# A change to a kernel

A Trainium2 kernel in raw Bass. Each change is traced through the code before it is run; then its result is given, and at the end why.

## The inputs

The reference program's inputs, by name, type and shape:

~~~text
x: float32 [16, 64, 128]
ctx_1024: float32 [16, 64, 128]
mask_1x1xSxS2_ik0: int32 [1, 1, 64, 64]
g_xattn: float32 [4]
g_ffn: float32 [4]
L0_xattn_w_q: float32 [128, 128]
L0_xattn_b_q: float32 [128]
L0_xattn_w_k: float32 [128, 128]
L0_xattn_b_k: float32 [128]
L0_xattn_w_v: float32 [128, 128]
L0_xattn_b_v: float32 [128]
L0_xattn_w_o: float32 [128, 128]
L0_xattn_b_o: float32 [128]
L0_ffn_gate_w: float32 [8, 128]
L0_ffn_gate_up_proj: float32 [8, 128, 256]
L0_ffn_down_proj: float32 [8, 128, 128]
L1_xattn_w_q: float32 [128, 128]
L1_xattn_b_q: float32 [128]
L1_xattn_w_k: float32 [128, 128]
L1_xattn_b_k: float32 [128]
L1_xattn_w_v: float32 [128, 128]
L1_xattn_b_v: float32 [128]
L1_xattn_w_o: float32 [128, 128]
L1_xattn_b_o: float32 [128]
L1_ffn_W_qkv: float32 [128, 384]
L1_ffn_b_qkv: float32 [384]
L1_ffn_W_gate: float32 [128, 8]
L1_ffn_b_gate: float32 [8]
L1_ffn_W_experts: float32 [8, 128, 128]
L1_ffn_b_experts: float32 [8, 128]
L2_xattn_W_proj: float32 [128, 128]
L2_xattn_b_proj: float32 [128]
L2_ffn_router_w1: float32 [128, 128]
L2_ffn_router_w2: float32 [128, 16]
L2_ffn_w1: float32 [16, 128, 256]
L2_ffn_w2: float32 [16, 128, 256]
L2_ffn_w3: float32 [16, 256, 128]
L3_ffn_norm_scale: float32 [128]
L3_ffn_gate_w: float32 [128, 8]
L3_ffn_gate_b: float32 [8]
L3_ffn_mlp1_w: float32 [8, 128, 512]
L3_ffn_mlp1_b: float32 [8, 512]
L3_ffn_mlp2_w: float32 [8, 256, 128]
L3_ffn_mlp2_b: float32 [8, 128]
~~~

## The kernel

This version passes the check below. Parts that the changes do not touch are left out, as marked.

~~~python
from contextlib import ExitStack
import numpy as np
import concourse.bass as bass
from concourse import mybir
ALU = mybir.AluOpType
ACT = mybir.ActivationFunctionType
AX = mybir.AxisListType.X
F32 = mybir.dt.float32
F32R = mybir.dt.float32r
BF16 = mybir.dt.bfloat16
I32 = mybir.dt.int32
P = 128
B, S, D = 16, 64, 128
# ... lines 14 to 27 left out
FFN_E = (8, 16, 8)
FFN_C = (1, 2, 2)
FFN_LN = (1, 5, 7)
UP_DMA = (1, 2, 1)
FFN_SPLITS = (2, 2, 1)
SPLIT_UP_AT = (0, 1, 2)
# ... lines 34 to 82 left out
def ffn_states():
    out, pairs, experts, dmas, splits = [], 0, 0, 0, 0
    for f in range(3):
        out.append((pairs, experts, dmas, splits))
        pairs += 2 * FFN_E[f] * FFN_C[f]
        experts += FFN_E[f]
        dmas += 16 * UP_DMA[f] * FFN_E[f] // 2
        splits += FFN_SPLITS[f] * FFN_E[f]
    return out
def run_experts(eng, f, body):
    body(0, True, False)
    with eng.Fori(1, FFN_E[f] // 2 - 1) as e:
        body(e, False, False)
    body(FFN_E[f] // 2 - 1, False, True)
# ... lines 97 to 103 left out
def run_tiles(eng, calls, tile_step, before_loop=None, while_draining=None):
# ... lines 105 to 111 left out
    for tau in range(NT, NT + DRAIN):
        tile_step(tau, len(calls) - 1, False)
        if while_draining:
            while_draining(tau - NT)
def after(eng, sem, value):
    if not (isinstance(value, int) and value <= 0):
        eng.wait_ge(sem, value)
def build(nc, a, comb_dram, out):
    with ExitStack() as ctx:
        def sb(name, shape, dt=F32):
            return ctx.enter_context(nc.sbuf_tensor(name, shape, dt))
        def sem(name):
            return ctx.enter_context(nc.semaphore(name))
# ... lines 125 to 157 left out
        be = by_expert[:, D:3 * D].rearrange("e (l d) -> e l d", l=2)
# ... lines 159 to 196 left out
        w_up = sb("w_up", [P, 2, 512])
        w_dn = sb("w_dn", [P, 2, 2, D])
        xT_hi = sb("xT_hi", [P, T], F32R)
        xT_lo = sb("xT_lo", [P, T], F32R)
        w_up_hi = sb("w_up_hi", [P, 2, 512], F32R)
        w_up_lo = sb("w_up_lo", [P, 2, 512], F32R)
        w_dn_hi = sb("w_dn_hi", [P, 2, 2, D], F32R)
        w_dn_lo = sb("w_dn_lo", [P, 2, 2, D], F32R)
# ... lines 205 to 227 left out
        ld_const, ld_x, ld_ctx, ld_w, ld_small, ld_late, ld_dup = (sem(n) for n in (
            "const_loaded", "x_loaded", "ctx_loaded", "proj_loaded", "small_loaded", "late_loaded", "dup_loaded"))
        k1_psum, k1_ready = sem("L1_keys_psum"), sem("L1_keys_ready")
        dve_done, pool_done, act_done = sem("dve_step_done"), sem("pool_step_done"), sem("act_step_done")
        gates_ready, consts_set, v_cleared = sem("gates_ready"), sem("consts_set"), sem("v_blocks_cleared")
        ctxT_psum, ctxT_ready = sem("ctxT_psum"), sem("ctxT_ready")
        wT_psum, wT_ready = sem("wT_psum"), sem("wT_ready")
        wo_psum, wo_ready = sem("wo_psum"), sem("wo_ready")
        rb_psum, rb_ready = sem("rot_bias_psum"), sem("rot_bias_ready")
        mask_ready, ro_psum, q_scale_ready = sem("mask_ready"), sem("row_open_psum"), sem("q_scale_ready")
        gw_psum, gw_ready = sem("gate_w_psum"), sem("gate_w_ready")
        b1_psum, b1_ready = sem("b1_psum"), sem("b1_ready")
        proj_psum, proj_ready = sem("proj_psum"), sem("proj_ready")
        v_psum, v_ready = sem("v_psum"), sem("v_ready")
        mv_ready, rstd_ready, xn_ready = sem("mv_ready"), sem("rstd_ready"), sem("xn_ready")
        xT_psum, xT_ready = sem("xT_psum"), sem("xT_ready")
        blocks_ready, scores_done, max_ready, shift_ready = (sem(n) for n in (
            "blocks_ready", "scores_done", "max_ready", "shift_ready"))
        exp_done, pT_psum, pT_ready, pv_done = (sem(n) for n in ("exp_done", "pT_psum", "pT_ready", "pv_done"))
        inv_ready, on_ready, oT_psum, oT_ready, y_psum, x_added = (sem(n) for n in (
            "inv_ready", "on_ready", "oT_psum", "oT_ready", "y_psum", "x_added"))
        logit_psum, comb_ready = sem("logit_psum"), sem("comb_ready")
        combT_psum, combT_ready, be_psum, be_added = (sem(n) for n in (
            "combT_psum", "combT_ready", "be_psum", "be_added"))
        e1_psum, e1_added = sem("expert1_psum"), sem("expert1_added")
# ... lines 253 to 259 stand in the diff
        glu_ready, sigmoid_ready, gated_ready, over_ready, lin_ready, plain_ready = (sem(n) for n in (
            "glu_ready", "sigmoid_ready", "gated_ready", "over_ready", "lin_ready", "plain_product_ready"))
        outT_ready, out_psum, out_added = sem("outT_ready"), sem("out_psum"), sem("out_added")
        logits_read = sem("logits_read")
        r1_psum, r1_ready, r2_psum, r2_ready, r2T_psum, rsel_ready = (sem(n) for n in (
            "r1_psum", "r1_ready", "r2_psum", "r2_ready", "r2T_psum", "rsel_ready"))
        s3_psum, s3_ready, p3_ready, p3T_psum, p3T_ready, o3_psum = (sem(n) for n in (
            "s3_psum", "s3_ready", "p3_ready", "p3T_psum", "p3T_ready", "o3_psum"))
        dve_to_act, act_to_dve = sem("shifted_logits_ready"), sem("exp_logits_ready")
        wo_split = sem("wo_split")
        eps_added, stats_ready = sem("eps_added"), sem("stats_ready")
        v3_ready = sem("context_values_ready")
        x_final, stored = sem("x_final"), sem("stored")
        block = ctx.enter_context(nc.Block())
        def tok(ap, p=P):
            return ap.rearrange("b s d -> (b s) d").rearrange("(t p) d -> p t d", p=p)
        @block.sync
        def _(sp):
            sp.dma_start(x_tok[:, :, :], tok(a["x"])).then_inc(ld_x, 16)
            sp.dma_start(ctx_tok[:, :, 0:D], tok(a["ctx_1024"])).then_inc(ld_ctx, 16)
            sp.dma_start(w_raw[:, :, :], a["projections"]).then_inc(ld_w, 16)
            sp.dma_start(we1[:, :, :], a["L1_ffn_W_experts"].rearrange("e d f -> d e f")).then_inc(ld_late, 16)
            for half in range(2):
                sp.dma_start(ctx_dup[half * S:(half + 1) * S, :, :],
                             a["ctx_1024"].rearrange("b s d -> s b d")).then_inc(ld_dup, 16)
            states = ffn_states()
            for f in range(3):
# ... lines 287 to 293 stand in the diff
                        sp.dma_start(dn[:, 0, :], a["L0_ffn_down_proj"][e, :, :]).then_inc(dn_loaded[slot], 16)
                    if f == 1:
                        sp.dma_start(up[:, 0:256], a["L2_ffn_w1"][e, :, :]).then_inc(up_loaded[slot], 16)
                        sp.dma_start(up[:, 256:512], a["L2_ffn_w2"][e, :, :]).then_inc(up_loaded[slot], 16)
                        sp.dma_start(dn, a["L2_ffn_w3"][e, :, :].rearrange("(c p) d -> p c d", p=P))\
                            .then_inc(dn_loaded[slot], 16)
                    if f == 2:
                        sp.dma_start(up, a["L3_ffn_mlp1_w"][e, :, :]).then_inc(up_loaded[slot], 16)
                        after(sp, down_psum, pair0 + per * (e - 1))
                        sp.dma_start(dn, a["L3_ffn_mlp2_w"][e, :, :].rearrange("(c p) d -> p c d", p=P))\
                            .then_inc(dn_loaded[slot], 16)
                def spread(e, slot):
# ... lines 306 to 312 stand in the diff
                    sp.wait_ge(rsel_ready, 1)
                    sp.dma_start(comb_dram[f].rearrange("e (t r) -> (e t) r", t=NT),
                                 rsel[:, :, :].rearrange("p f s -> p (f s)")).then_inc(comb_stored, 16)
                else:
                    sp.wait_ge(combT_ready, (1, 0, 3)[f])
                    sp.dma_start(comb_dram[f], combT[:, :]).then_inc(comb_stored, 16)
                sp.wait_ge(comb_stored, 16 * (f + 1))
                after(sp, hid_ready, pair0)
                spread(0, 0)
                spread(1, 1)
                with sp.Fori(1, FFN_E[f] // 2) as ep:
                    for slot in range(2):
                        load(2 * ep + slot, slot)
                        spread(2 * ep + slot, slot)
            sp.wait_ge(x_final, 1)
            sp.dma_start(tok(out), x_tok[:, :, :]).then_inc(stored, 16)
            sp.wait_ge(stored, 16)
        @block.tensor
        def _(pe):
            def mm(o, l, r, start=True, stop=True):
                return nc.tensor.matmul(o, l, r, start=start, stop=stop)
            def transposes_of_x(n, src, half):
# ... lines 335 to 370 left out
            def project(w, src, half):
                n = count[0]
                after(pe, proj_ready, n - 3)
# ... lines 374 to 376 left out
            def values(w, src, groups):
                for g in groups:
                    n = vcount[0]
                    after(pe, v_ready, n - 1)
# ... lines 381 to 406 left out
            def mha(*calls, while_draining=None):
# ... lines 408 to 411 left out
                def step(tau, s, i, steady):
                    u = 1 - s
                    at = place(calls, i, 2 * tau + s, B, steady)
                    if at:
                        m, b, g = at
                        pe.wait_ge(blocks_ready, 2 * g + 2)
                        after(pe, shift_ready, g - 1)
# ... lines 419 to 423 left out
                    if at:
                        m, b, g = at
                        pe.wait_ge(exp_done, g + 1)
                        after(pe, pT_ready, g)
# ... lines 428 to 432 left out
                    if at:
                        m, b, g = at
                        pe.wait_ge(pT_ready, g + 1)
                        after(pe, on_ready, g - 1)
# ... lines 437 to 441 left out
                    if at:
                        m, b, g = at
                        pe.wait_ge(on_ready, g + 1)
                        after(pe, oT_ready, g)
                        nc.tensor.transpose(bank[6][:, u * P:(u + 1) * P], o_norm[:, u, :, :, :], ident)\
                            .then_inc(oT_psum, 1)
                def tile_step(tau, i, steady):
# ... lines 449 to 451 left out
                    if at:
                        m, t, g = at
                        pe.wait_ge(oT_ready, 2 * g + 2)
                        after(pe, x_added, g)
# ... lines 456 to 458 left out
                    if at:
# ... lines 460 to 462 left out
                        after(pe, xT_ready, NT * n + t)
                        nc.tensor.transpose(bank[3][:, 0:P], xn_slot[:, :], ident).then_inc(xT_psum, 1)
                run_tiles(pe, calls, tile_step, while_draining=while_draining)
# ... lines 466 to 475 left out
                    router(i, gate_w[:, i, :], range(4) if k == 0 else (3 + k,))
                return hook
            def router_hidden(half):
                pe.wait_ge(xT_ready, NT * 5 + 4 * half + 4)
                mm(bank[half][:, :], rw1[:, :], xT[:, half * HALF:(half + 1) * HALF]).then_inc(r1_psum, 1)
            def early_hidden(k):
                if k == 0:
                    pe.wait_ge(shift_ready, B * 4)
                    router_hidden(0)
            def combine_transposed(i):
                pe.wait_ge(comb_ready, i)
                for t in range(NT):
                    last = nc.tensor.transpose(bank[6 + t // 4][0:8, (t % 4) * P:(t % 4 + 1) * P], comb[:, t, 0:8], ident)
                last.then_inc(combT_psum, 1)
            def ffn(f, state, between=None):
                chunks = FFN_C[f]
                per = 2 * chunks
                pair0, exp0, dma0, split0 = state
                acc = [False, False]
                lag = DOWN_LAG[f]
                def up(e, k, c):
# ... lines 497 to 503 stand in the diff
                        after(pe, glu_ready, local - 1)
                        after(pe, over_ready, local - 1)
                    pb = 2 * ((k * chunks + c) % 2)
                    g, u = {0: (slice(0, 128), slice(128, 256)),
                            1: (slice(c * 128, c * 128 + 128), slice(256 + c * 128, 384 + c * 128)),
                            2: (slice(256 * c, 256 * c + 256, 2), slice(256 * c + 1, 256 * c + 256, 2))}[f]
                    ts = slice(half * HALF, (half + 1) * HALF)
                    for o, cols in ((bank[pb], g), (bank[pb + 1], u)):
                        hi, lo = w_up_hi[:, slot, cols], w_up_lo[:, slot, cols]
                        mm(o[:, :], lo, xT_hi[:, ts], stop=False)
                        mm(o[:, :], hi, xT_hi[:, ts], start=False, stop=False)
                        last = mm(o[:, :], hi, xT_lo[:, ts], start=False)
                    last.then_inc(up_psum, 1)
                def down(e, k, c, last_body=False):
                    local = (4 * e + k) * chunks + c
                    slot, half, u = k // 2, k % 2, (k * chunks + c) % RING
                    start = not acc[half]
                    acc[half] = True
# ... lines 522 to 528 stand in the diff
                        mm(o, hi, hid_hi[:, u, :], start=False, stop=False)
                        mm(o, hi, hid_lo[:, u, :], start=False, stop=stop).then_inc(down_psum, 1)
                    else:
                        if half == 0 and c == 0:
                            pe.wait_ge(dn_loaded[slot], 16 * (exp0 // 2 + 1 + e))
                        pe.wait_ge(hid_ready, pair0 + local + 1)
                        mm(o, w_dn[:, slot, c, :], hid[:, u, :], start=start, stop=stop).then_inc(down_psum, 1)
                def body(e, first, last):
                    pairs = [(k, c) for k in range(4) for c in range(chunks)]
                    for j, (k, c) in enumerate(pairs):
                        up(e, k, c)
                        if first and between:
                            between(j)
                        if j >= lag:
                            down(e, *pairs[j - lag], last)
                        elif not first:
                            down(e - 1, *pairs[j - lag])
                    if last:
                        for k, c in pairs[-lag:]:
                            down(e, k, c, last)
                for half in range(2):
                    pe.wait_ge(x_lo_ready, 2 * f + half + 1)
# ... lines 551 to 561 left out
            states = ffn_states()
# ... lines 563 to 568 left out
            mha(0, while_draining=early_router(0, 0))
# ... lines 570 to 581 left out
            mha(1, while_draining=early_router(1, 1))
# ... lines 583 to 596 left out
            for q in range(NT):
                pair, g = q // 2, q % 2
                after(pe, e1_added, 8 * (q - 1))
# ... lines 600 to 604 left out
            mha(2, 3, while_draining=early_hidden)
# ... lines 606 to 640 left out
        def _(act):
# ... lines 642 to 686 left out
            def mha(*calls, while_draining=None):
                def step(tau, s, i, steady):
                    u = 1 - s
                    at = place(calls, i, 2 * tau + s - 1, B, steady)
                    if at:
                        m, b, g = at
                        act.wait_ge(pT_psum, g + 1)
                        after(act, pv_done, g - 1)
                        act.copy(probsT[:, u, :, :], bank[2][:, :].rearrange("p (i q) -> p i q", i=QUAD))\
                            .then_inc(pT_ready, 1)
                    at = place(calls, i, 2 * tau + s, B, steady)
                    if at:
                        m, b, g = at
                        act.wait_ge(shift_ready, g + 1)
                        after(act, pT_psum, g - 1)
                        act.activation(probs[:, s, :, :], shifted[:, s, :, :], ACT.Exp).then_inc(exp_done, 1)
                    at = place(calls, i, 2 * tau + s - 3, B, steady)
                    if at:
                        m, b, g = at
                        act.wait_ge(oT_psum, g + 1)
                        if s == 1:
                            after(act, y_psum, place(calls, i, tau - 1, NT, steady)[2])
                        act.copy(oT[0:64, :, u * S:(u + 1) * S],
                                 bank[6][0:64, u * P:(u + 1) * P].rearrange("p (j q) -> p j q", j=2)).then_inc(oT_ready, 1)
                def tile_step(tau, i, steady):
                    step(tau, 0, i, steady)
                    step(tau, 1, i, steady)
                    at = place(calls, i, tau - 4, NT, steady)
                    if at:
                        m, t, g = at
                        act.wait_ge(xT_psum, NT * NEXT_LN[m] + t + 1)
                        act.copy(xT[:, bass.ds(t * P, P)], bank[3][:, 0:P]).then_inc(xT_ready, 1)
                run_tiles(act, calls, tile_step, while_draining=while_draining)
            def split_up(f, e, slot):
                pair0, exp0, dma0, split0 = ffn_states()[f]
                act.wait_ge(up_loaded[slot], dma0 + 16 * UP_DMA[f] * (e + 1))
                after(act, up_psum, pair0 + 2 * FFN_C[f] * (2 * e + slot - 1))
                n = 256 if f == 0 else 512
                act.copy(w_up_hi[:, slot, 0:n], w_up[:, slot, 0:n]).then_inc(w_hi_ready, 1)
            def split_down(f, e, slot):
                pair0, exp0, dma0, split0 = ffn_states()[f]
                chunks = FFN_C[f]
                act.wait_ge(dn_loaded[slot], 16 * (exp0 // 2 + 1 + e))
                after(act, down_psum, pair0 + 2 * chunks * (2 * e + slot - 1))
                act.copy(w_dn_hi[:, slot, 0:chunks, :], w_dn[:, slot, 0:chunks, :]).then_inc(w_hi_ready, 1)
# ... lines 732 to 735 left out
            def early_splits(f):
                def hook(k):
                    if k == 0:
                        split_x(f, 0)
                    if k == 1 and f == 1:
                        router_hidden(0)
                    if k == 2:
                        split_up(f, 0, 0)
                        split_down(f, 0, 0)
                return hook
# ... lines 746 to 748 left out
            def ffn(f, state, router):
                chunks = FFN_C[f]
                per = 2 * chunks
                pair0, exp0, dma0, split0 = state
                def leading(local, u):
                    act.wait_ge(hid_ready, pair0 + local + 1)
                    after(act, down_psum, pair0 + local - RING + 1)
                    act.copy(hid_hi[:, u, :], hid[:, u, :]).then_inc(hi_ready, 1)
                def body(e, first, last):
                    for j in range(4 * chunks):
                        local = 4 * chunks * e + j
                        n = pair0 + local
                        u, ej, slot = j % 2, j % per, j // per
                        act.wait_ge(up_psum, n + 1)
                        if f < 2:
                            after(act, product_ready, n - 1)
# ... lines 765 to 767 left out
                        else:
                            c = j % chunks
                            act.wait_ge(glu_ready, local + 1)
                            after(act, lin_ready, local - 1)
                            after(act, gated_ready, local - 1)
# ... lines 773 to 777 left out
                            after(act, plain_ready, local - 1)
                            act.activation(lin[:, u, :], over[:, u, :], ACT.Relu, scale=-1.0, bias=fourteen[:, :])\
                                .then_inc(lin_ready, 1)
                        if ej == SPLIT_UP_AT[f] and not (last and slot):
                            split_up(f, e + slot, 1 - slot)
                        if f < 2 and ej == per - 1 and not (last and slot):
                            split_down(f, e + slot, 1 - slot)
                    if last and f < 2:
                        leading(4 * chunks * e + 4 * chunks - 1, RING - 1)
# ... lines 787 to 789 left out
                if f == 2:
                    split_up(f, 0, 0)
                router()
                run_experts(act, f, body)
                for half in range(2):
                    act.wait_ge(down_psum, pair0 + per * FFN_E[f] + (1 if f == 2 else 0))
# ... lines 796 to 812 left out
            states = ffn_states()
# ... lines 814 to 817 left out
            mha(0, while_draining=early_splits(0))
# ... lines 819 to 829 left out
            mha(1)
# ... lines 831 to 835 left out
            mha(2, 3, while_draining=early_splits(1))
# ... lines 837 to 852 left out
        def _(pool):
# ... lines 854 to 873 left out
            def mha(*calls, while_draining=None):
                def step(tau, s, i, steady):
                    at = place(calls, i, 2 * tau + s, B, steady)
                    if not at:
                        return
                    m, b, g = at
                    q_src, k_src = ((qT, kT[:, 0, :]), (qT, kT[:, 1, :]), (qT, kT[:, 0, :]), (xT, ctxT))[m]
                    cols = bass.ds(b * S, S)
                    if m == 3 and not steady:
                        pool.wait_ge(xT_ready, NT * NEXT_LN[2] + b // 2 + 1)
                    after(pool, scores_done, g - 1)
                    pool.tensor_tensor(q_blk[:, s, :, :], q_src[:, cols].unsqueeze(1).broadcast_to([P, 2, S]),
                                       q_scale[:, 0 if m < 2 else 1, :, :], ALU.mult).then_inc(blocks_ready, 1)
                    pool.tensor_tensor(k_blk[:, s, :, :], k_src[:, cols].unsqueeze(1).broadcast_to([P, PAIR, S]),
                                       const[:, C_PM:C_PM + PAIR].unsqueeze(2).broadcast_to([P, PAIR, S]), ALU.mult)\
                        .then_inc(blocks_ready, 1)
                def tile_step(tau, i, steady):
                    step(tau, 0, i, steady)
                    step(tau, 1, i, steady)
                    at = place(calls, i, tau - 4, NT, steady)
                    if at:
                        m, t, g = at
                        pool.wait_ge(mv_ready, NT * NEXT_LN[m] + t + 1)
                        pool.tensor_tensor(var_slot[:, :], mv_slot[:, 1:2], eps_col[:, :], ALU.add).then_inc(eps_added, 1)
                        pool.wait_ge(eps_added, g + 1)
                        pool.tensor_tensor(rstd_slot[:, :], var_slot[:, :], minus_half[:, 0:1], ALU.pow)\
                            .then_inc(rstd_ready, 1)
                def halves_ready(m):
                    if m == 3:
                        pool.wait_ge(xT_ready, NT * (NEXT_LN[2] + 1))
                    else:
                        pool.wait_ge(proj_ready, (8, 10, 14)[m])
                pool.wait_ge(q_scale_ready, 1)
                pool.wait_ge(proj_ready, (4, 9, 12)[calls[0]])
                if calls[0] == 1:
                    pool.wait_ge(k1_ready, 2)
                run_tiles(pool, calls, tile_step, halves_ready, while_draining)
            def split_up(f, slot, n):
# ... lines 912 to 923 stand in the diff
                        split_up(f, 0, 1)
                        split_down(f, 0, 2)
                return hook
            def ffn(f, state):
                chunks = FFN_C[f]
                per = 2 * chunks
                pair0, exp0, dma0, split0 = state
                def body(e, first, last):
                    for j in range(4 * chunks):
                        local = 4 * chunks * e + j
                        n = pair0 + local
                        u, ej, slot = j % 2, j % per, j // per
                        half = ej // chunks
                        if f < 2:
                            if ej == 0:
                                pool.wait_ge(comb_loaded[slot], 16 * (exp0 // 2 + 1 + e))
                            pool.wait_ge(product_ready, n + 1)
                            after(pool, lo_ready, n - RING + 1)
                            pool.tensor_tensor(hid[:, j % RING, :], product[:, u, :],
                                               comb_row[:, slot, half * HALF:(half + 1) * HALF], ALU.mult)\
                                .then_inc(hid_ready, 1)
                        else:
                            pool.wait_ge(sigmoid_ready, local + 1)
                            after(pool, plain_ready, local - 1)
# ... lines 948 to 959 stand in the diff
            pool.memset(v_blk[:, :, :, :], 0.0).then_inc(v_cleared, 1)
            pool.wait_ge(v_cleared, 1)
            ones = v_blk[:, :, :, :].rearrange("p m b (i j c) -> p (m b i) j c", i=QUAD, j=2)
            for j in range(2):
                pool.memset(ones[j * S:(j + 1) * S, :, j, VW - 1:VW], 1.0).then_inc(v_cleared, 1)
                pool.wait_ge(v_cleared, j + 2)
            pool.wait_ge(ld_dup, 32)
            for j in range(2):
                rows = slice(j * S, (j + 1) * S)
                dst = v_blk[rows, 3, :, :].rearrange("p b (i j c) -> p b i j c", i=QUAD, j=2)[:, :, :, j, 0:2 * DK]
# ... lines 970 to 976 stand in the diff
            mha(2, 3, while_draining=early_splits(1))
            ffn(1, states[1])
            rstd_of(6)
            rstd_of(7)
            for half in range(2):
                ts = slice(4 * half, 4 * half + 4)
                pool.wait_ge(mv_ready, 8 * NT + 4 * half + 4)
                link(pool.tensor_tensor(var_eps[:, ts], mv[:, ts, 0], mv[:, ts, 0], ALU.mult))
                link(pool.tensor_tensor(var_eps[:, ts], var_eps[:, ts], mv[:, ts, 1], ALU.add))
                link(pool.tensor_scalar(var_eps[:, ts], var_eps[:, ts], LN_EPS, None, ALU.add))
                pool.tensor_tensor(rstd[:, ts], var_eps[:, ts], minus_half[:, ts], ALU.pow).then_inc(rstd_ready, 4)
            ffn(2, states[2])
        @block.vector
        def _(dve):
            v = nc.vector
            done = [0]
            def link(ins):
                done[0] += 1
                ins.then_inc(dve_done, 1)
                dve.wait_ge(dve_done, done[0])
            count = [0]
# ... lines 998 to 1034 left out
            def normed(n, half, counted=True):
                dve.wait_ge(mv_ready, NT * n + 4 * half + 4)
                dve.wait_ge(rstd_ready, NT * n + 4 * half + 4)
                for t in range(4 * half, 4 * half + 4):
                    ins = v.tensor_scalar(x_norm[:, t, :], x_tok[:, t, :], mv[:, t, 0:1], rstd[:, t:t + 1],
                                          ALU.subtract, ALU.mult)
# ... lines 1041 to 1049 left out
            def mha(*calls, while_draining=None):
                def subtract_max(tau, s, i, steady):
                    at = place(calls, i, 2 * tau + s, B, steady)
                    if at:
# ... lines 1054 to 1058 left out
                        after(dve, exp_done, g - 1)
                        v.tensor_tensor(shifted[:, s, :, :], scores,
                                        row_max[:, s, :].unsqueeze(2).broadcast_to([P, PAIR, S]), ALU.subtract)\
                            .then_inc(shift_ready, 1)
                def normalise(tau, s, i, steady):
                    at = place(calls, i, 2 * tau + s - 2, B, steady)
                    if at:
# ... lines 1066 to 1070 left out
                        after(dve, oT_psum, g - 1)
# ... lines 1072 to 1076 left out
                def tile_step(tau, i, steady):
# ... lines 1078 to 1086 left out
                    if norm:
# ... lines 1088 to 1090 left out
                        v.tensor_scalar(xn_slot[:, :], x_tok[:, bass.ds(t, 1), :].rearrange("p o d -> p (o d)"),
                                        mv_slot[:, 0:1], rstd_slot[:, :], ALU.subtract, ALU.mult).then_inc(xn_ready, 1)
# ... lines 1093 to 1106 left out
                run_tiles(dve, calls, tile_step, while_draining=while_draining)
                dve.wait_ge(xn_ready, NT * (NEXT_LN[calls[-1]] + 1))
            def top2_router(i, k, bias_i):
# ... lines 1110 to 1124 left out
                v.tensor_tensor(logits[:, :, :], logits[:, :, :], e_max[:, :].unsqueeze(2).broadcast_to([P, NT, 8]),
                                ALU.subtract).then_inc(dve_to_act, 1)
# ... lines 1127 to 1137 left out
                                         e_sum[:, :].unsqueeze(2).broadcast_to([P, NT, 8]), ALU.mult))
                if i < 2:
                    share(0)
                link(v.tensor_tensor(logits[:, :, :], logits[:, :, :], top[:, :, :], ALU.mult))
                if i == 0:
                    share(1e-9)
                    share(1e-9)
                if i == 2:
                    share(0)
                gate = gates[:, (4, 5, 7)[i]:(4, 5, 7)[i] + 1]
                ins = v.tensor_scalar(comb[:, :, 0:8], logits[:, :, :], gate, None, ALU.mult)
                ins.then_inc(comb_ready, 1)
                dve.wait_ge(comb_ready, i + 1)
            def add_biases(i):
                dve.wait_ge(be_psum, i)
                for g in range(2):
                    xs = x_tok[:, 4 * g:4 * g + 4, :]
                    ins = v.tensor_tensor(xs, xs, bank[4 + g][:, :].rearrange("p (t d) -> p t d", t=4), ALU.add)
                ins.then_inc(be_added, 1)
                dve.wait_ge(be_added, i)
            def split_x(f, half):
                ts = slice(half * HALF, (half + 1) * HALF)
# ... lines 1160 to 1169 stand in the diff
                per = 2 * chunks
                pair0, exp0, dma0, split0 = state
                def trailing(local, u):
                    dve.wait_ge(hi_ready, pair0 + local + 1)
                    after(dve, down_psum, pair0 + local - RING + 1)
                    v.tensor_tensor(hid_lo[:, u, :], hid[:, u, :], hid_hi[:, u, :].bitcast(F32), ALU.subtract)\
                        .then_inc(lo_ready, 1)
                def weighted(e, local, j):
                    u, ej, slot = j % 2, j % per, j // per
                    half = ej // chunks
                    dve.wait_ge(gated_ready, local + 1)
                    dve.wait_ge(lin_ready, local + 1)
                    after(dve, hid_ready, pair0 + local - 1)
                    v.scalar_tensor_tensor(product[:, u, :], lin[:, u, :], -6.0, gated[:, u, :], ALU.add, ALU.mult)\
                        .then_inc(plain_ready, 1)
                    if ej == 0:
                        dve.wait_ge(comb_loaded[slot], 16 * (exp0 // 2 + 1 + e))
                    dve.wait_ge(plain_ready, local + 1)
                    after(dve, down_psum, pair0 + local - RING + 1)
                    v.tensor_tensor(hid[:, j % RING, :], product[:, u, :],
                                    comb_row[:, slot, half * HALF:(half + 1) * HALF], ALU.mult).then_inc(hid_ready, 1)
                def body(e, first, last):
                    pairs = 4 * chunks
                    for j in range(pairs):
                        local = pairs * e + j
                        n = pair0 + local
                        u = j % 2
                        if f < 2:
                            dve.wait_ge(silu_ready, n + 1)
                            after(dve, hid_ready, n - 1)
                            v.tensor_tensor(product[:, u, :], act_out[:, u, :], bank[2 * u + 1][:, :], ALU.mult)\
                                .then_inc(product_ready, 1)
                            if not (first and j == 0):
                                trailing(local - 1, (j - 1) % RING)
                        else:
                            ej, slot = j % per, j // per
                            dve.wait_ge(up_psum, n + 1)
                            after(dve, gated_ready, local - 1)
                            v.tensor_scalar(glu[:, u, :], bank[2 * u][:, :],
                                            b1_col[:, j % chunks, 0, bass.ds(2 * e + slot, 1)], 7.0, ALU.add, ALU.min)\
                                .then_inc(glu_ready, 1)
                            if j > 0:
# ... lines 1212 to 1217 stand in the diff
                        else:
                            weighted(e, pairs * e + pairs - 1, pairs - 1)
# ... lines 1220 to 1225 stand in the diff
                    dve.wait_ge(out_psum, 2 * f + half + 1)
                    xs = x_tok[:, 4 * half:4 * half + 4, :]
                    v.tensor_tensor(xs, xs, bank[4 + half][:, :].rearrange("p (t d) -> p t d", t=4), ALU.add)\
                        .then_inc(out_added, 1)
                dve.wait_ge(out_added, 2 * (f + 1))
            states = ffn_states()
            dve.wait_ge(ld_x, 16)
            layer_norm(0)
            dve.wait_ge(ld_const, 16)
            v.tensor_copy(dup_bf[:, :], const[:, C_DUP:C_DUP + P])
            dve.wait_ge(ld_w, 16)
            for m, w in enumerate((w_raw[:, 3, :], w_raw[:, 7, :], ident, w_raw[:, 8, :])):
                ins = v.tensor_copy(wo_by_j2[:, m, :, :].rearrange("n j (p d) -> n j p d", d=DK),
                                    w.rearrange("n (p j d) -> n j p d", j=2, d=DK))
            ins.then_inc(wo_split, 1)
            dve.wait_ge(ld_small, 16 * 4)
            link(v.tensor_scalar(mask_open[:, :], mask_i[:, :], 0, None, ALU.not_equal))
            v.tensor_scalar(mask_low[:, :], mask_open[:, :], -1.0, BIG, ALU.add, ALU.mult)
            v.reduce_max(row_open[:, :], mask_open[:, :], AX).then_inc(mask_ready, 1)
            dve.wait_ge(rb_psum, 1)
            v.tensor_copy(biases[:, 6:8], bank[6][:, 0:2]).then_inc(rb_ready, 1)
# ... lines 1247 to 1262 left out
            mha(0, while_draining=early_splits(0))
# ... lines 1264 to 1268 left out
            mha(1)
# ... lines 1270 to 1273 left out
            for q in range(NT):
                pair, g = q // 2, q % 2
                dve.wait_ge(e1_psum, q + 1)
                for e in range(4):
                    for i in range(2):
                        t = 2 * pair + i
                        after(dve, e1_added, n - 1)
# ... lines 1281 to 1285 left out
            mha(2, 3, while_draining=early_splits(1))
            def choice_router():
# ... lines 1288 to 1294 left out
                v.tensor_tensor(rwork[:, :, :], src, over_tokens(rcol[:, :]), ALU.subtract).then_inc(dve_to_act, 1)
# ... lines 1296 to 1316 left out
            for g in range(2):
# ... lines 1318 to 1323 left out
                for half in range(2):
                    rows = slice(half * S, (half + 1) * S)
                    ins = v.tensor_tensor(s3[rows, 4 * g:4 * g + 4, :], src[rows, :, half * S:(half + 1) * S],
                                          m3[rows, 4 * g:4 * g + 4].unsqueeze(2).broadcast_to([S, 4, S]), ALU.subtract)
# ... lines 1328 to 1357 left out
def kernel(**inputs):
# ... lines 1359 to 1369 left out
    comb_dram = [nc.dram_tensor(f"combine_{f}", (FFN_E[f], T), F32, kind="Internal").ap() for f in range(3)]
# ... lines 1371 to 1373 left out
~~~

## The check

Each version is built for the chip and then run in the instruction-level simulator with its race detector on. The run must end, and the outputs must be finite and agree with the reference within bounds. A version can fail by a data race, a semaphore race, a deadlock, NaN or inf, wrong values, a read of memory that it has not written, or a refusal by the build. The simulator fills memory that was never written with NaN and refuses most reads of bytes that still belong to an earlier tile. The race detector takes semaphore waits and drains, with what follows from them, as order. Queue order serves between TensorE's matmuls and transposes, except in the row-tile case below; on another engine it does not order a compute instruction's write after an earlier compute instruction's read, whatever the distance. It also counts as data races, when nothing orders them, two engines on one PSUM bank and 32-partition quadrant, reads included; two matmuls from different row tiles of one tiling mode into one bank and quadrant; and two Pool instructions in which different Q7 cores both read or both write the same 16 partitions, the cores being counted from each operand's start partition. A wait on an engine's compute instruction covers its earlier compute instructions. Most reads of SBUF or PSUM bytes last written under another tensor's name are refused, padding included.

## Change 1, to the kernel above

~~~diff
--- before.py
+++ after.py
@@ -253,7 +253,8 @@
         up_loaded = [sem("even_up_loaded"), sem("odd_up_loaded")]
         dn_loaded = [sem("even_down_loaded"), sem("odd_down_loaded")]
         x_hi_ready, x_lo_ready = sem("x_hi_ready"), sem("x_lo_ready")
-        w_hi_ready, w_lo_ready = sem("w_hi_ready"), sem("w_lo_ready")
+        w_hi_ready = sem("w_hi_ready")
+        w_lo_ready = [sem(f"w_lo_ready_{f}") for f in range(3)]
         comb_stored, comb_loaded = sem("comb_stored"), [sem("even_comb_loaded"), sem("odd_comb_loaded")]
         up_psum, silu_ready, product_ready, hid_ready, hi_ready, lo_ready, down_psum = (sem(n) for n in (
             "up_psum", "silu_ready", "product_ready", "hid_ready", "hi_ready", "lo_ready", "down_psum"))
@@ -287,7 +288,7 @@
                 pair0, exp0, dma0, split0 = states[f]
                 per = 2 * FFN_C[f]
                 def load(e, slot):
-                    after(sp, w_lo_ready, split0 + FFN_SPLITS[f] * (e - 1))
+                    after(sp, w_lo_ready[f], FFN_SPLITS[f] * (e - 1))
                     up, dn = w_up[:, slot, :], w_dn[:, slot, :, :]
                     if f == 0:
                         sp.dma_start(up[:, 0:2 * D], a["L0_ffn_gate_up_proj"][e, :, :]).then_inc(up_loaded[slot], 16)
@@ -306,7 +307,8 @@
                     after(sp, hid_ready, pair0 + per * (e - 1))
                     sp.dma_start(comb_row[:, slot, :], comb_dram[f][e, :].partition_broadcast(P))\
                         .then_inc(comb_loaded[slot], 16)
-                after(sp, w_lo_ready, split0)
+                if f > 0:
+                    sp.wait_ge(w_lo_ready[f - 1], FFN_SPLITS[f - 1] * FFN_E[f - 1])
                 load(0, 0)
                 load(1, 1)
                 if f == 1:
@@ -497,7 +499,7 @@
                     slot, half = k // 2, k % 2
                     local = (4 * e + k) * chunks + c
                     if half == 0 and c == 0:
-                        pe.wait_ge(w_lo_ready, split0 + FFN_SPLITS[f] * (2 * e + slot) + 1)
+                        pe.wait_ge(w_lo_ready[f], FFN_SPLITS[f] * (2 * e + slot) + 1)
                     if f < 2:
                         after(pe, product_ready, pair0 + local - 1)
                     else:
@@ -522,7 +524,7 @@
                     stop = last_body and f < 2 and k >= 2 and c == chunks - 1
                     o = bank[6 + half][:, :]
                     if f < 2:
-                        pe.wait_ge(w_lo_ready, split0 + FFN_SPLITS[f] * (2 * e + slot + 1))
+                        pe.wait_ge(w_lo_ready[f], FFN_SPLITS[f] * (2 * e + slot + 1))
                         pe.wait_ge(lo_ready, pair0 + local + 1)
                         hi, lo = w_dn_hi[:, slot, c, :], w_dn_lo[:, slot, c, :]
                         mm(o, lo, hid_hi[:, u, :], start=start, stop=False)
@@ -912,12 +914,12 @@
                 pool.wait_ge(w_hi_ready, ffn_states()[f][3] + n)
                 m = 256 if f == 0 else 512
                 pool.tensor_tensor(w_up_lo[:, slot, 0:m], w_up[:, slot, 0:m], w_up_hi[:, slot, 0:m].bitcast(F32),
-                                   ALU.subtract).then_inc(w_lo_ready, 1)
+                                   ALU.subtract).then_inc(w_lo_ready[f], 1)
             def split_down(f, slot, n):
                 chunks = FFN_C[f]
                 pool.wait_ge(w_hi_ready, ffn_states()[f][3] + n)
                 pool.tensor_tensor(w_dn_lo[:, slot, 0:chunks, :], w_dn[:, slot, 0:chunks, :],
-                                   w_dn_hi[:, slot, 0:chunks, :].bitcast(F32), ALU.subtract).then_inc(w_lo_ready, 1)
+                                   w_dn_hi[:, slot, 0:chunks, :].bitcast(F32), ALU.subtract).then_inc(w_lo_ready[f], 1)
             def early_splits(f):
                 def hook(k):
                     if k == 3:
@@ -948,12 +950,11 @@
                             pool.tensor_tensor(gated[:, u, :], glu[:, u, :], act_out[:, u, :], ALU.mult)\
                                 .then_inc(gated_ready, 1)
                         before = FFN_SPLITS[f] * (2 * e + slot + 1)
-                        if ej == SPLIT_UP_AT[f] and not (last and slot):
-                            split_up(f, 1 - slot, before + 1)
-                        if f < 2 and ej == per - 1 and not (last and slot):
-                            split_down(f, 1 - slot, before + 2)
-                if f == 2:
-                    split_up(f, 0, 1)
+                        if f == 1 and not (last and slot):
+                            if ej == SPLIT_UP_AT[f]:
+                                split_up(f, 1 - slot, before + 1)
+                            if ej == per - 1:
+                                split_down(f, 1 - slot, before + 2)
                 run_experts(pool, f, body)
             states = ffn_states()
             rstd_of(0)
@@ -970,7 +971,7 @@
                 src = ctx_dup[rows, :, :].rearrange("p b (i j c) -> p b i j c", i=QUAD, j=2)[:, :, :, j, :]
                 pool.tensor_copy(dst, src).then_inc(v3_ready, 1)
                 pool.wait_ge(v3_ready, j + 1)
-            mha(0, while_draining=early_splits(0))
+            mha(0)
             ffn(0, states[0])
             rstd_of(2)
             mha(1)
@@ -1160,10 +1161,22 @@
                 dve.wait_ge(x_hi_ready, 2 * f + half + 1)
                 v.tensor_tensor(xT_lo[:, ts], xT[:, ts], xT_hi[:, ts].bitcast(F32), ALU.subtract)\
                     .then_inc(x_lo_ready, 1)
+            def split_up(f, slot, n):
+                m = 256 if f == 0 else 512
+                dve.wait_ge(w_hi_ready, ffn_states()[f][3] + n)
+                v.tensor_tensor(w_up_lo[:, slot, 0:m], w_up[:, slot, 0:m], w_up_hi[:, slot, 0:m].bitcast(F32),
+                                ALU.subtract).then_inc(w_lo_ready[f], 1)
+            def split_down(f, slot, n):
+                dve.wait_ge(w_hi_ready, ffn_states()[f][3] + n)
+                v.tensor_tensor(w_dn_lo[:, slot, 0, :], w_dn[:, slot, 0, :], w_dn_hi[:, slot, 0, :].bitcast(F32),
+                                ALU.subtract).then_inc(w_lo_ready[f], 1)
             def early_splits(f):
                 def hook(k):
                     if k == 1:
                         split_x(f, 0)
+                    if k == 3 and f == 0:
+                        split_up(0, 0, 1)
+                        split_down(0, 0, 2)
                 return hook
             def ffn(f, state, router):
                 chunks = FFN_C[f]
@@ -1212,6 +1225,12 @@
                                 weighted(e, local - 1, j - 1)
                             elif not first:
                                 weighted(e - 1, local - 1, pairs - 1)
+                        before = FFN_SPLITS[f] * (2 * e + j // per + 1)
+                        if f != 1 and not (last and j // per):
+                            if j % per == SPLIT_UP_AT[f]:
+                                split_up(f, 1 - j // per, before + 1)
+                            if f == 0 and j % per == per - 1:
+                                split_down(f, 1 - j // per, before + 2)
                     if last:
                         if f < 2:
                             trailing(pairs * e + pairs - 1, RING - 1)
@@ -1220,6 +1239,8 @@
                 if f == 2:
                     split_x(f, 0)
                 split_x(f, 1)
+                if f == 2:
+                    split_up(f, 0, 1)
                 router()
                 run_experts(dve, f, body)
                 for half in range(2):
~~~

### Trace

1. The hunks, in order.
 - Semaphores: `w_lo_ready` becomes three, one per FFN; `w_hi_ready` stays single.
 - SP `load`: waits `w_lo_ready[f]` with no `split0`.
 - SP, before `load(0, 0)`: waits for the whole count of `w_lo_ready[f - 1]` when `f > 0`.
 - PE `up` and `down`: the same re-basing.
 - Pool `split_up`, `split_down`: increment `w_lo_ready[f]`.
 - Pool `ffn`: splits only for f = 1; the f = 2 opening split goes.
 - Pool `mha(0)`: loses its hook.
 - DVE: gains `split_up`, `split_down` writing `w_up_lo`, `w_dn_lo`; the hook at k = 3, the body and the f = 2 opening call them.

2. Constants. `ffn_states()` gives (0,0,0,0), (16,8,64,16), (80,24,320,48). `w_hi_ready` still runs across all FFNs: ACT makes 16, then 32, then 8. The DVE wait is `ffn_states()[f][3] + n`, so based at 0 for f = 0 and 48 for f = 2, which matches the unchanged ACT increments.

3. Increment totals. f = 0 on DVE: the hook gives 2 (expert 0). Each body e gives up and down of expert 2e+1 at j = 0, 1, and of expert 2e+2 at j = 2, 3, the latter dropped in the last body. That is 2 + 4·4 − 2 = 16 = 2·8, what SP waits for before f = 1. f = 1 on Pool: 2 + 8·4 − 2 = 32 = 2·16, what SP waits for before f = 2. f = 2: 1 + 4·2 − 1 = 8. Each semaphore has one incrementing engine, so no wait can be met by a mixture. This rules out a semaphore race from such a mixture.

4. Values in the f = 0 loop. At j = 0, `before` = 2(2e+1) = 4e+2 and the wait is 4e+3; ACT's up split of expert 2e+1 is its (4e+3)th. j = 1: 4e+4. j = 2: `before` = 4e+4, wait 4e+5. j = 3: 4e+6. PE `up` for slot 1 waits 2(2e+1)+1 = 4e+3, and `down` 4e+4. They agree for e = 0, 1 and 3 (the last body stops at 16).

5. Does DVE, now blocking on ACT's split, starve ACT? In body e, j = 0, DVE has already issued product 4e and trailing 4e−1. ACT's `split_up(f, e, 1)` needs `up_psum` 4e and the load of expert 2e+1. SP's load waits `w_lo_ready[0]` 2·2e = 4e, made by earlier bodies, and `hid_ready` 4e−2 from the preceding `spread`. Nothing later on DVE is needed.

6. At j = 1 ACT's `split_down` waits `down_psum` 4e, the last pair of the previous body. That matmul needs `lo_ready` 4e, which is `trailing(local - 1, ...)` at j = 0. `DOWN_LAG` is in a line left out. With lag 2 the down follows `up` 4e+1; with 3 it follows `up` 4e+2, needing `product_ready` 4e+1 and `w_lo_ready[0]` 4e+3, both finished at j = 0. With 4 it follows `up` 4e+3, needing `product_ready` 4e+2, issued at j = 1 before the split. No cycle for any of these.

7. j = 3 is the tighter one: `down_psum` 4e+2 needs `lo_ready` 4e+2, trailing of 4e+1, done at j = 2. With lag 3 it follows `up` 4e+4, needing `w_lo_ready[0]` 4e+5, DVE's own split at j = 2. That split waits on ACT's j = 2 split, hence on SP `load(2e+2, 0)`, which needs count 4e+2, already made. Lag 4 adds `product_ready` 4e+4, issued at j = 3 ahead of the split. The loop advances.

8. The hook. DVE runs it at k = 3 after its drain step; ACT makes `w_hi_ready` 1 and 2 at k = 2. ACT's waits there are the loads (SP has only skipped waits before them) and non-positive `up_psum`, `down_psum`. ACT's tile step at k = 2 can need DVE only through steps DVE has already passed. The drain is at least four steps: `place(calls, i, tau - 4, NT, steady)` must still serve t = NT−1. For f = 1 the DVE hook is gated by `f == 0`, and Pool keeps `early_splits(1)`.

9. f = 2 opening. DVE: `split_x`, `split_x`, then `split_up(0's slot)` waiting `w_hi_ready` 49, then `router()`. ACT also does `split_up(f, 0, 0)` before `router()`, so the router exchange is on neither side of the wait. ACT needs `up_loaded[0]` 336; SP issues it after `w_lo_ready[1]` 32, all from Pool's finished f = 1. ACT's own lines just before are left out; DVE's preceding `split_x` waits already lie on the same prefix. No cycle.

10. f = 2 body. At j = 2 DVE has done glu of 8e+2 and `weighted` through 8e+1, then waits 48 + 2e+2. ACT at j = 2 needs `glu_ready` local+1 and `plain_ready` local−1, both made. The load of expert 2e+1 needs `w_lo_ready[2]` 2e, and, by SP order, `down_psum` and `hid_ready` 76+8e, pairs four behind the previous body's end. At j = 6 the load of 2e+2 needs `down_psum` 80+8e by SP order; DVE's hids reach 8e+5, and `up` may run to 8e+7 without DVE's help. It advances at any lag below 7.

11. Overwrites. Could DVE write `w_up_lo` or `w_dn_lo` under a PE read? DVE waits `w_hi_ready`, whose ACT copy came after `up_psum` or `down_psum` of the slot's last expert, so the matmuls are finished. When Pool takes the buffers for f = 1 and DVE for f = 2, ACT has first waited `down_psum` 16 and 80 at the end of the FFN, so both the earlier writer and PE precede. ACT rewriting `w_up_hi` while DVE reads it: PE's `up_psum` follows its wait on `w_lo_ready[f]`, which follows that read.

12. SP rewriting `w_up`, `w_dn`: `load(e)` waits 2(e−1), experts 0 to e−2 complete including the down split, since DVE's order is up, down per expert. For f = 2, `dn` also waits `down_psum`.

13. Orders lost with Pool's old increments: SP overwrites `comb_row` under its own `hid_ready` wait; PE reads hidden data under `lo_ready` or `hid_ready`; Pool's first f = 2 product waits `sigmoid_ready`. None of these rode on the removed waits.

14. Legality. DVE `tensor_tensor` subtract of F32 inputs into F32R has the same form as `split_x`. Both inputs start at partition 0, so the different-quadrant condition of the Trainium skill's VectorE page does not arise. `w_dn[:, slot, 0, :]` covers the only chunk of f = 0, which is all ACT writes and PE reads there. Two more semaphores sit beside roughly 120 printed ones, under the 256 on the core, of which some are reserved.

15. Weighing. The riskiest new access is the f = 0 `split_down` at j = 3, where DVE waits for ACT while ACT waits for matmuls fed by DVE; `trailing(local - 1, (j - 1) % RING)` and the product standing ahead of the split close it. Counts, overwrites and semaphore owners all hold. The residual risk lies in the omitted lags. The forecast is a pass.

Verdict before the run: it passes the check (chance of passing: 90 in 100).

### Result

The version passed the check.

## Why change 1 passed

A near version failed with a semaphore race:

~~~text
SemaphoreRace: SP (I-6997) waits for semaphore $168 w_lo_ready >= 2, which can be met by Pool (I-4232) (incremented it to 2) and also by DVE (I-5242) (incremented it to 3): on hardware the wait may pass after either.
~~~

From that version to this one (the hunks that bear on the fault; 5 others are left out):

~~~diff
--- before.py
+++ after.py
@@ -254,5 +254,6 @@
         dn_loaded = [sem("even_down_loaded"), sem("odd_down_loaded")]
         x_hi_ready, x_lo_ready = sem("x_hi_ready"), sem("x_lo_ready")
-        w_hi_ready, w_lo_ready = sem("w_hi_ready"), sem("w_lo_ready")
+        w_hi_ready = sem("w_hi_ready")
+        w_lo_ready = [sem(f"w_lo_ready_{f}") for f in range(3)]
         comb_stored, comb_loaded = sem("comb_stored"), [sem("even_comb_loaded"), sem("odd_comb_loaded")]
         up_psum, silu_ready, product_ready, hid_ready, hi_ready, lo_ready, down_psum = (sem(n) for n in (
@@ -288,5 +289,5 @@
                 per = 2 * FFN_C[f]
                 def load(e, slot):
-                    after(sp, w_lo_ready, split0 + FFN_SPLITS[f] * (e - 1))
+                    after(sp, w_lo_ready[f], FFN_SPLITS[f] * (e - 1))
                     up, dn = w_up[:, slot, :], w_dn[:, slot, :, :]
                     if f == 0:
@@ -913,10 +915,10 @@
                 m = 256 if f == 0 else 512
                 pool.tensor_tensor(w_up_lo[:, slot, 0:m], w_up[:, slot, 0:m], w_up_hi[:, slot, 0:m].bitcast(F32),
-                                   ALU.subtract).then_inc(w_lo_ready, 1)
+                                   ALU.subtract).then_inc(w_lo_ready[f], 1)
             def split_down(f, slot, n):
                 chunks = FFN_C[f]
                 pool.wait_ge(w_hi_ready, ffn_states()[f][3] + n)
                 pool.tensor_tensor(w_dn_lo[:, slot, 0:chunks, :], w_dn[:, slot, 0:chunks, :],
-                                   w_dn_hi[:, slot, 0:chunks, :].bitcast(F32), ALU.subtract).then_inc(w_lo_ready, 1)
+                                   w_dn_hi[:, slot, 0:chunks, :].bitcast(F32), ALU.subtract).then_inc(w_lo_ready[f], 1)
             def early_splits(f):
                 def hook(k):
@@ -972,5 +972,5 @@
                 pool.tensor_copy(dst, src).then_inc(v3_ready, 1)
                 pool.wait_ge(v3_ready, j + 1)
-            mha(0, while_draining=early_splits(0))
+            mha(0)
             ffn(0, states[0])
             rstd_of(2)
@@ -1162,8 +1162,20 @@
                 v.tensor_tensor(xT_lo[:, ts], xT[:, ts], xT_hi[:, ts].bitcast(F32), ALU.subtract)\
                     .then_inc(x_lo_ready, 1)
+            def split_up(f, slot, n):
+                m = 256 if f == 0 else 512
+                dve.wait_ge(w_hi_ready, ffn_states()[f][3] + n)
+                v.tensor_tensor(w_up_lo[:, slot, 0:m], w_up[:, slot, 0:m], w_up_hi[:, slot, 0:m].bitcast(F32),
+                                ALU.subtract).then_inc(w_lo_ready[f], 1)
+            def split_down(f, slot, n):
+                dve.wait_ge(w_hi_ready, ffn_states()[f][3] + n)
+                v.tensor_tensor(w_dn_lo[:, slot, 0, :], w_dn[:, slot, 0, :], w_dn_hi[:, slot, 0, :].bitcast(F32),
+                                ALU.subtract).then_inc(w_lo_ready[f], 1)
             def early_splits(f):
                 def hook(k):
                     if k == 1:
                         split_x(f, 0)
+                    if k == 3 and f == 0:
+                        split_up(0, 0, 1)
+                        split_down(0, 0, 2)
                 return hook
             def ffn(f, state, router):
@@ -1214,16 +1226,10 @@
                             elif not first:
                                 weighted(e - 1, local - 1, pairs - 1)
-                        before = split0 + FFN_SPLITS[f] * (2 * e + j // per + 1)
+                        before = FFN_SPLITS[f] * (2 * e + j // per + 1)
                         if f != 1 and not (last and j // per):
-                            nxt = 1 - j // per
                             if j % per == SPLIT_UP_AT[f]:
-                                n = 256 if f == 0 else 512
-                                dve.wait_ge(w_hi_ready, before + 1)
-                                v.tensor_tensor(w_up_lo[:, nxt, 0:n], w_up[:, nxt, 0:n],
-                                                w_up_hi[:, nxt, 0:n].bitcast(F32), ALU.subtract).then_inc(w_lo_ready, 1)
+                                split_up(f, 1 - j // per, before + 1)
                             if f == 0 and j % per == per - 1:
-                                dve.wait_ge(w_hi_ready, before + 2)
-                                v.tensor_tensor(w_dn_lo[:, nxt, 0, :], w_dn[:, nxt, 0, :],
-                                                w_dn_hi[:, nxt, 0, :].bitcast(F32), ALU.subtract).then_inc(w_lo_ready, 1)
+                                split_down(f, 1 - j // per, before + 2)
                     if last:
                         if f < 2:
~~~

The weakest place is the first FFN's low-part count, which SP, PE and the splitting engine share.

In the near version Pool's hook in `mha(0, while_draining=early_splits(0))` made increments 1 and 2 of a single `w_lo_ready`. DVE made the rest of the first FFN's 16, starting with the split of expert 1's up weights behind `dve.wait_ge(w_hi_ready, before + 1)`, a wait for 3. That chain passes through ACT's third copy and PE's first `up`, which needs only Pool's first increment, so nothing puts Pool's second before DVE's first. SP's `load(2, 0)` waits for 2(2 − 1) = 2. The message names this pair: Pool I-4232 to 2, DVE I-5242 to 3. A count of 2 could therefore be one Pool and one DVE increment while `w_dn_lo` is still being computed from the slot SP reloads.

In this version the hook line `if k == 3 and f == 0:` puts `split_up(0, 0, 1)` and `split_down(0, 0, 2)` on DVE, and `mha(0)` drops Pool's. Each `w_lo_ready[f]` then has one incrementing engine: DVE, Pool, DVE, with totals 16, 32 and 8. Whether either half of the repair alone suffices is not run. The rule, that a wait must not be one that either of two unordered increments can meet, is the message's; the single ownership is in the code.

On a chip. No chip run of this version is shown, and a pass in the simulator leaves that open.

The trace in hindsight. The forecast was right. Step 3 decided it: "Each semaphore has one incrementing engine", with totals recounted as 16, 32 and 8, is exactly what the near version lacked.

Step 14 is loose to the point of false: "roughly 120 printed ones". The printed names before the change make 109, and 111 after it, still under the 256 on the core, of which some are reserved.

The values in steps 4 to 12 recompute, among them the wait for 4e+5, the `down_psum` waits for 4e and 4e+2, and `up_loaded` 336. Steps 6, 7 and 10 rested on the unprinted `DOWN_LAG` and on left-out ACT lines; step 8 inferred a drain of at least four steps. The pass settles those doubts for the simulator, showing no deadlock.

To carry over. When part of a job moves to another engine, list every increment of the shared counter by engine, and check that each increment a wait does not count is ordered after that wait or after the increments it counts; here the early prologue increments moved with the loop's.
